# A change to a kernel

A Trainium2 kernel in raw Bass. Each change is traced through the code before it is run; then its result is given, and at the end why.

## The inputs

The reference program's inputs, by name, type and shape:

~~~text
L0_attn_hidden_states: float32 [2, 512, 512]
L0_attn_w_q: float32 [512, 4096]
L0_attn_w_k: float32 [512, 1024]
L0_attn_w_v: float32 [512, 1024]
L0_attn_w_o: float32 [4096, 512]
L0_ffn_codebook: float32 [8192, 8]
L0_ffn_idx_gate: int32 [1376, 64]
L0_ffn_idx_up: int32 [1376, 64]
L0_ffn_idx_down: int32 [512, 172]
L1_attn_qkv_w: float32 [12288, 512]
L1_attn_out_w: float32 [512, 4096]
L1_attn_gate_w: float32 [4096, 512]
L1_attn_norm_w: float32 [4096]
L1_ffn_w_gate: int32 [1376, 512]
L1_ffn_w_up: int32 [1376, 512]
L1_ffn_w_down: int32 [512, 1376]
L1_ffn_scale_gate: float32 []
L1_ffn_scale_up: float32 []
L1_ffn_scale_down: float32 []
~~~

## The kernel

This version passes the check below. Parts that the changes do not touch are left out, as marked.

~~~python
from contextlib import ExitStack
import concourse.bass as bass
from concourse import mybir
F32 = mybir.dt.float32
F32R = mybir.dt.float32r
I32 = mybir.dt.int32
BF16 = mybir.dt.bfloat16
F16 = mybir.dt.float16
AX = mybir.AxisListType
U32 = mybir.dt.uint32
ALU = mybir.AluOpType
ACT = mybir.ActivationFunctionType
P = 128
TOK = 1024
SEQ = 512
TILES = TOK // P
D = 512
KB = D // P
# ... lines 19 to 21 left out
FF = 1376
FT = (FF + P - 1) // P
# ... lines 24 to 31 left out
PIECES = [(0, [(0, q) for q in range(4)]),
# ... lines 33 to 35 left out
S_AT = [(2, 256), (2, 0), (1, 0), (0, 0)]
# ... lines 37 to 105 left out
def build(nc, x, w_q, w_k, w_v, w_o, codebook, idx, qkv_w, out_w, gate_w, norm_w, decay,
          wf_gate, wf_up, wf_down, scales, out, wdram, phases="ABCD"):
    ctx = ExitStack()
    with ctx:
        def sb(name, shape, dt=F32):
            return ctx.enter_context(nc.sbuf_tensor(name, shape, dt))
        def sem(name):
            return ctx.enter_context(nc.semaphore(name))
        acc = sb("acc", [P, TILES, D])
        x_hi = sb("x_hi", [P, KB, TOK], F32R)
        x_lo = sb("x_lo", [P, KB, TOK], F32R)
        identity = sb("identity", [P, P])
        mask = sb("mask", [P, SEQ])
        eps = sb("eps", [P, 1])
# ... lines 120 to 128 left out
        stats = sb("stats", [P, TILES, 6])
        mean_var = sb("mean_var", [P, TILES, 2])
        deviation = sb("deviation", [P, TILES])
        rstd = sb("rstd", [P, TILES])
        banks = [ctx.enter_context(nc.psum_tensor(f"bank{i}", [P, 512], F32)) for i in range(8)]
        def arenas(name, r_cols, f_cols, h_cols=0):
            stack = ExitStack()
            def cutter(arena, total):
                at = [0]
# ... lines 138 to 152 left out
            if h_cols:
                halves = [stack.enter_context(nc.sbuf_tensor(f"{t}_{name}", [P, h_cols], dt))
                          for t, dt in (("bf16", BF16), ("fp16", F16))]
                return cutter(rounded, r_cols), cutter(plain, f_cols), [cutter(h, h_cols) for h in halves], stack.close
            return cutter(rounded, r_cols), cutter(plain, f_cols), stack.close
        consts_ready = sem("consts_ready")
        may_load = sem("may_load")
# ... lines 160 to 218 stand in the diff
                    for i in range(TILES):
# ... lines 220 to 230 stand in the diff
            e.dma_start(codes_at[:, k, :].bitcast(I32), idx[bass.ts(t, 1), k, :, :].rearrange("a p c -> (a p) c")
                        ).then_inc(loaded[k], 16)
        def start_sync(e):
            if "B" in phases:
                load_idx(e, 0, 0, first_idx_loaded)
                load_idx(e, 1, 0, first_idx_loaded)
            e.dma_start(acc[:], x.rearrange("(t p) d -> p t d", p=P)).then_inc(x_loaded, 16)
        const_step = sem("const_step")
        zeroed = sem("zeroed")
        def start_vector(e):
            e.memset(identity[:], 0.0).then_inc(zeroed, 1)
            e.memset(mask[:], 0.0).then_inc(zeroed, 1)
            e.memset(eps[:], EPS).then_inc(zeroed, 1)
            e.memset(stats[:, 0, 0:1], 0.0).then_inc(zeroed, 1)
        def start_gpsimd(e):
            e.wait_ge(zeroed, 4)
            e.affine_select(out=identity[:], in_=identity[:], compare_op=ALU.not_equal, fill=1.0, base=0,
# ... lines 248 to 253 left out
                   allow_small_or_imprecise_dtypes=True).then_inc(const_step, 1)
            e.wait_ge(const_step, 4)
            e.memset(stats[:, 0, 0:1], 0.0).then_inc(consts_ready, 1)
# ... lines 257 to 263 stand in the diff
            return e.matmul(out_ap, l_lo, r_hi, start=False, stop=stop)
        if "A" in phases:
            cut_r, cut_f, close = arenas("a", 27136, 8736)
            W_SHAPE = {"k": (KB, P), "v": (KB, P), "q": (KB, GROUP * P), "o": (GROUP, D)}
# ... lines 268 to 271 left out
            v_hi, v_lo = cut_r(TILES, P), cut_r(TILES, P)
# ... lines 273 to 289 left out
            w_loaded = {k: sem(f"w{k}_loaded") for k in "kvqo"}
            w_hi_done = {k: sem(f"w{k}_hi_done") for k in "kvqo"}
            w_ready = {k: sem(f"w{k}_ready") for k in "kvqo"}
            unit_made, unit_hi, unit_out = sem("unit_made"), sem("unit_hi"), sem("unit_out")
            scores_made, masked, neg_done = sem("scores_made"), sem("masked"), sem("neg_done")
            exp_done, inv_done, probs_ready = sem("exp_done"), sem("inv_done"), sem("probs_ready")
            t_made, t_hi, t_out = sem("t_made"), sem("t_hi"), sem("t_out")
            pv_made, pv_hi, pv_out = sem("pv_made"), sem("pv_hi"), sem("pv_out")
            S_BANK, T_BANK, O_BANK, U_BANK = 0, 3, 5, 6
# ... lines 299 to 335 left out
            def a_tensor(e):
# ... lines 337 to 365 left out
                def run(g, first, last, tail=False):
                    for item, seen, base, plan, n in where(g, first, last, tail):
                        k = item[0]
                        if cnt.kind(item) == "unit":
                            u = seen["unit"]
                            if not (first and u <= 2):
                                e.wait_ge(unit_out, base["unit"] + u - 2)
# ... lines 373 to 378 left out
                            if k == "X":
                                e.wait_ge(unit_out, unit_number(plan, base, ("V", item[1])))
# ... lines 381 to 386 left out
                        elif k == "S":
                            s = item[1]
                            b = s // GROUP
                            e.wait_ge(unit_out, unit_number(plan, base, ("Q", s)))
                            if not (first and s == 0):
                                e.wait_ge(masked, (g * 8 + s) * QT)
                            for q in range(QT):
                                bank, at = S_AT[q]
# ... lines 395 to 412 left out
                        elif k == "PV":
# ... lines 414 to 417 left out
                            if piece == 0:
                                if s == 0:
                                    e.wait_ge(unit_out, unit_number(plan, base, ("X", 1)))
# ... lines 421 to 432 left out
            def a_scalar(e):
# ... lines 434 to 446 left out
                def run(g, first, last, tail=False):
                    for item, seen, base, plan, n in where(g, first, last, tail):
                        k = item[0]
                        if k in ("K", "Q", "X"):
# ... lines 451 to 453 left out
                            if k == "K":
# ... lines 455 to 457 left out
                                e.activation(k_hi[:, r], bank[:], ACT.Copy).then_inc(unit_hi, 1)
                            elif k == "Q":
# ... lines 460 to 462 left out
                                e.activation(q_hi[:, s % 2, :], bank[:], ACT.Copy, scale=SCALE).then_inc(unit_hi, 1)
                            else:
# ... lines 465 to 467 left out
                                e.activation(v_hi[:, r, :], bank[:].rearrange("p (a b) -> p a b", b=P),
                                             ACT.Copy).then_inc(unit_hi, 1)
                        elif k == "E":
# ... lines 471 to 473 left out
                            for q in range(QT):
                                c = slice(P_AT[q], P_AT[q] + (q + 1) * P)
                                e.activation(probs[:, s % 2, c], probs[:, s % 2, c], ACT.Exp,
                                             bias=neg_max[:, s % 2, q:q + 1],
                                             accum_out=row_sum[:, s % 2, q:q + 1]).then_inc(exp_done, 1)
                        elif k == "T":
                            s, piece = item[1:]
                            G = g - 1 if s == 7 else g
                            at, blocks = PIECES[piece]
# ... lines 483 to 486 left out
                            e.activation(pt_hi[:, at:at + w], banks[T_BANK + (3 * s + piece) % 2][:, 0:w],
                                         ACT.Copy).then_inc(t_hi, 1)
                        elif k == "PV" and item[2] == 2:
# ... lines 490 to 496 left out
                            e.activation(at_hi[:, b, h, :], banks[O_BANK][:], ACT.Copy).then_inc(pv_hi, 1)
# ... lines 498 to 504 left out
            def a_vector(e):
                def prep(k, g, part):
                    e.wait_ge(w_hi_done[k], g * W_PARTS[k] + part + 1)
                    e.tensor_tensor(w_part(w_lo[k], k, part), w_part(stage[k], k, part),
                                    w_part(w_hi[k], k, part).bitcast(F32), ALU.subtract).then_inc(w_ready[k], 1)
                def run(g, first, last, tail=False):
                    n_hi = 0
                    for item, seen, base, plan, n in where(g, first, last, tail):
                        k = item[0]
                        if k == "V":
                            e.wait_ge(unit_made, base["unit"] + seen["unit"])
                            e.tensor_copy(v_whole[:, item[1], :], banks[U_BANK + (seen["unit"] - 1) % 2][:]
                                          ).then_inc(unit_out, 1)
                        elif k in ("K", "Q", "X"):
# ... lines 519 to 521 left out
                            if k == "K":
                                r = slice(item[1] * SEQ, (item[1] + 1) * SEQ)
                                e.tensor_tensor(k_lo[:, r], bank[:], k_hi[:, r].bitcast(F32),
                                                ALU.subtract).then_inc(unit_out, 1)
                            elif k == "Q":
                                s = item[1]
                                e.scalar_tensor_tensor(out=q_lo[:, s % 2, :], in0=bank[:], scalar=SCALE,
                                                       in1=q_hi[:, s % 2, :].bitcast(F32), op0=ALU.mult,
                                                       op1=ALU.subtract).then_inc(unit_out, 1)
                            else:
                                r = slice(item[1] * 4, item[1] * 4 + 4)
                                e.tensor_tensor(v_lo[:, r, :], bank[:].rearrange("p (a b) -> p a b", b=P),
                                                v_hi[:, r, :].bitcast(F32), ALU.subtract).then_inc(unit_out, 1)
                        elif k == "O":
                            t = item[1] * 4 + item[2]
                            e.wait_ge(unit_made, base["unit"] + seen["unit"])
                            e.tensor_tensor(acc[:, t, :], acc[:, t, :], banks[U_BANK + (seen["unit"] - 1) % 2][:],
                                            ALU.add).then_inc(unit_out, 1)
                        elif k == "S":
# ... lines 541 to 546 left out
                            for q in range(QT):
                                bank, at = S_AT[q]
# ... lines 549 to 553 left out
                            e.tensor_scalar(neg_max[:, s % 2, :], row_max[:, s % 2, :], -1.0, None,
                                            ALU.mult).then_inc(neg_done, 1)
                        elif k == "N":
# ... lines 557 to 559 left out
                            e.reciprocal(row_inv[:, s % 2, :], row_sum[:, s % 2, :]).then_inc(inv_done, 1)
# ... lines 561 to 566 left out
                        elif k == "T":
                            s, piece = item[1:]
                            G = g - 1 if s == 7 else g
                            at, blocks = PIECES[piece]
                            w = len(blocks) * P
                            e.wait_ge(t_hi, (G * 8 + s) * 3 + piece + 1)
                            e.tensor_tensor(pt_lo[:, at:at + w], banks[T_BANK + (3 * s + piece) % 2][:, 0:w],
                                            pt_hi[:, at:at + w].bitcast(F32), ALU.subtract).then_inc(t_out, 1)
                        elif k == "PV" and item[2] == 2:
# ... lines 576 to 579 left out
                            e.tensor_tensor(at_lo[:, b, h, :], banks[O_BANK][:], at_hi[:, b, h, :].bitcast(F32),
                                            ALU.subtract).then_inc(pv_out, 1)
                        elif k == "W":
# ... lines 583 to 588 left out
                run(KV_HEADS, False, False, True)
            engines["sync"].append(a_sync)
            engines["scalar"].append(a_scalar)
# ... lines 592 to 599 stand in the diff
            N_CODES = D // CODE
            paced = sem("paced")
            IN_FLIGHT = 8
            def gather_gpsimd(e):
# ... lines 604 to 607 left out
                def body(t, first, last):
                    m = FLAST if last else P
                    for k in range(2):
# ... lines 611 to 618 left out
                        for c in range(N_CODES):
                            if c == 0:
                                e.tensor_tensor(pool_pace[:, k:k + 1], eps[0:1, :], eps[0:1, :],
                                                ALU.add).then_inc(paced, 1)
# ... lines 623 to 625 left out
                            if c == IN_FLIGHT:
# ... lines 627 to 630 left out
                                elif not first:
# ... lines 632 to 634 left out
                        write(1, t)
                body(0, True, False)
                with e.Fori(1, FT - 1) as t:
# ... lines 638 to 644 stand in the diff
                cut_r, cut_f, close = arenas(name, 10240, 5120)
            g_hi, g_lo = cut_r(2, KB, P), cut_r(2, KB, P)
            u_hi, u_lo = cut_r(2, KB, P), cut_r(2, KB, P)
            d_hi, d_lo = cut_r(2, D), cut_r(2, D)
            h_hi, h_lo = cut_r(2, TOK), cut_r(2, TOK)
            stage = [cut_f(3, D), cut_f(3, D)]
            gate = cut_f(2, SEQ)
            inner = cut_f(2, SEQ)
            if coded:
# ... lines 654 to 668 left out
                pick = {k: sem(f"pick_{k}") for k in
# ... lines 670 to 672 left out
            G_BANK, U_BANK, D_BANK, T_BANK, D_RING = 0, 2, 4, 6, 4
            s = {k: sem(f"{name}_{k}") for k in
# ... lines 675 to 686 left out
            def is_int(t, v):
                return isinstance(t, int) and t == v
            def late(n, k):
                return not isinstance(n, int) or n >= k
            def sync(e):
                def load(t, par, m):
                    rows = t * P if isinstance(t, int) else e.snap(t * P)
                    tiles2 = t * 2 if isinstance(t, int) else e.snap(t * 2)
                    now = t if isinstance(t, int) else e.snap(t)
                    whole_tiles, left, so_far = (v if isinstance(t, int) else e.snap(v) for v in
                                                 ((t + 1) * 16, (t - 1) * 3, t * per_load))
# ... lines 698 to 704 stand in the diff
                        for k in range(1 if is_int(t, FT - 1) else 2):
                            e.wait_ge(written[k], whole_tiles)
                        e.sem_inc(may_load, 1)
                    if not (isinstance(t, int) and t < 2):
                        e.wait_ge(s["w_made"] if coded else s["w_ready"], left)
# ... lines 710 to 716 stand in the diff
                        n = 1 if is_int(t, FT - 1) else 2
                        e.dma_start(stage[par][:, 0:n, :], wdram[bass.ds(tiles2, n), :, :].rearrange("k p c -> p k c")
                                    ).then_inc(done, 16)
                        if is_int(t, FT - 1):
# ... lines 721 to 723 left out
                    for k, w in enumerate((wf_gate, wf_up)):
                        e.dma_start(stage[par][:, k, :].rearrange("p (a b) -> p a b", a=KB)[:, :, 0:m].bitcast(I32),
                                    w.rearrange("(c p) n -> p c n", p=P)[:, :, bass.ds(rows, m)]).then_inc(done, 16)
                    e.dma_start(stage[par][0:m, 2, :].bitcast(I32), wf_down[bass.ds(rows, m), :]).then_inc(done, 16)
# ... lines 728 to 734 stand in the diff
            per_load = 16 if coded else 48
            def dest(k, par, lo):
                return {0: (g_hi, g_lo), 1: (u_hi, u_lo), 2: (d_hi, d_lo)}[k][lo][:, par]
# ... lines 738 to 741 left out
            def source(k, par, m):
                b = banks[T_BANK + (par + k) % 2][:] if coded else stage[par][:, k, :].bitcast(I32)
                return width(k, m, b if k == 2 else b.rearrange("p (a b) -> p a b", a=KB))
# ... lines 745 to 750 left out
            def tensor(e):
                def turn(k, t, par, m):
# ... lines 753 to 758 left out
                    if k < 2 and late(t, 2):
                        e.wait_ge(s["down_out"], (t if is_int(t, FT - 1) else t - 1) * TILES)
# ... lines 761 to 809 left out
                def up(t, par, m, half, matrices=(0, 1)):
                    r = slice(half * SEQ, (half + 1) * SEQ)
                    for k in matrices:
                        hi, lo, bank, made, out_ = ((g_hi, g_lo, G_BANK, "g_made", "silu_done"),
# ... lines 814 to 818 left out
                        if not coded and not is_int(t, 0):
                            e.wait_ge(s[out_], t * 2 + half - 1)
# ... lines 821 to 824 left out
                def down_tile(t, par, m, i):
                    if i == 0:
                        e.wait_ge(s["w_ready"], t * 3 + 3)
                    if i == 0 or (is_int(t, FT - 1) and i == TILES // 2):
                        e.wait_ge(s["h_ready"], t * 2 + (1 if is_int(t, FT - 1) and i == 0 else 2))
                    if coded and i == T_BANK - D_BANK:
                        e.wait_ge(s["w_ready"], t * 3 + (3 if isinstance(t, int) and t >= FT - 2 else 6))
                    if not (is_int(t, 0) and i < D_RING):
                        e.wait_ge(s["down_out"], t * TILES + i + 1 - D_RING)
                    r = slice(i * P, (i + 1) * P)
                    three(e, banks[D_BANK + i % D_RING][:], h_hi[0:m, par, r], h_lo[0:m, par, r], d_hi[0:m, par, :],
                          d_lo[0:m, par, :], True, True).then_inc(s["down_made"], 1)
# ... lines 837 to 839 left out
                def body(t, par, m):
                    nxt = next_of(t, par, m)
                    if coded and not nxt:
                        up(t, par, m, 0, (0,))
                        up(t, par, m, 1, (0,))
                        turn(1, t, par, m)
                        turn(2, t, par, m)
                        up(t, par, m, 0, (1,))
                        up(t, par, m, 1, (1,))
                        return
# ... lines 850 to 862 stand in the diff
            def scalar(e):
                def part(k, t, par, m):
                    if coded:
                        e.wait_ge(s["w_made"], t * 3 + k + 1)
                    elif k == 0:
                        e.wait_ge(s["loaded"], (t + 1) * per_load)
                    if not (isinstance(t, int) and t < 2):
                        if k < 2:
                            e.wait_ge(s["u_made"], (t - 1) * 2)
                        else:
                            e.wait_ge(s["down_made"], (t - 1) * TILES)
                    e.activation(width(k, m, dest(k, par, 0)), source(k, par, m), ACT.Copy,
                                 scale=1.0 if coded else scale_of(k, m)).then_inc(s["w_hi_done"], 1)
                def silu(t, par, m, half):
                    e.wait_ge(s["g_made"], t * 2 + half + 1)
                    if not is_int(t, 0):
                        e.wait_ge(s["inner_done"], t * 2 + half - 1)
                    e.activation(gate[0:m, half, :], banks[G_BANK + half][0:m, :], ACT.Silu).then_inc(s["silu_done"], 1)
                def high(t, par, m, half):
                    e.wait_ge(s["inner_done"], t * 2 + half + 1)
                    if not (isinstance(t, int) and t < 2):
                        e.wait_ge(s["down_made"], (t - 1) * TILES)
                    r = slice(half * SEQ, (half + 1) * SEQ)
                    e.activation(h_hi[0:m, par, r], inner[0:m, half, :], ACT.Copy).then_inc(s["h_hi_done"], 1)
# ... lines 887 to 893 left out
                def body(t, par, m):
# ... lines 895 to 916 left out
                    if nxt and coded:
                        spread_copies(nxt[0], range(2, ROUNDS))
                        part(0, *nxt)
                        if not is_int(nxt[0], FT - 1):
                            part(1, *nxt)
                    elif nxt:
                        part(2, *nxt)
                e.wait_ge(ready, 1)
                if not coded:
                    e.wait_ge(s["scales_loaded"], 16)
                else:
# ... lines 928 to 934 stand in the diff
                    e.scalar_tensor_tensor(out=width(k, m, dest(k, par, 1)), in0=source(k, par, m),
                                           scalar=1.0 if coded else scale_of(k, m),
                                           in1=width(k, m, dest(k, par, 0)).bitcast(F32), op0=ALU.mult,
                                           op1=ALU.subtract).then_inc(s["w_ready"], 1)
                def mult(t, par, m, half):
                    e.wait_ge(s["silu_done"], t * 2 + half + 1)
                    e.wait_ge(s["u_made"], t * 2 + half + 1)
                    if not is_int(t, 0):
                        e.wait_ge(s["h_ready"], t * 2 + half - 1)
                    e.tensor_tensor(inner[0:m, half, :], gate[0:m, half, :], banks[U_BANK + half][0:m, :],
                                    ALU.mult).then_inc(s["inner_done"], 1)
                def low(t, par, m, half):
                    r = slice(half * SEQ, (half + 1) * SEQ)
# ... lines 948 to 960 stand in the diff
                    for n in range(3):
                        flat = parts[n].rearrange("p a b -> p (a b)")
                        e.tensor_copy(flat, left).then_inc(pick["book_part"], 1)
                        e.wait_ge(pick["book_part"], 2 * n + 1)
                        if n < 2:
                            e.tensor_tensor(rest[:, n, :], left, flat, ALU.subtract).then_inc(pick["book_part"], 1)
# ... lines 967 to 983 left out
                def gather(t, par, lows=None):
# ... lines 985 to 992 left out
                    def take(q):
# ... lines 994 to 1003 left out
                        e.tensor_reduce(down_rows[:, q * w:(q + 1) * w].rearrange("p (g k) -> p g k", g=ROUND),
                                        masked_f[:, q % 2, :].rearrange("p (g l k) -> p g k l", g=ROUND, l=LO),
                                        AX.X, ALU.add).then_inc(pick["reduced"], 1)
                    for q in range(2):
                        hot(q)
                        if lows is not None:
# ... lines 1010 to 1016 stand in the diff
                        if q >= ROUNDS - 2 and not is_int(t, FT - 1):
                            part(q - (ROUNDS - 2), t, par, P)
                    if is_int(t, FT - 1):
                        add(t - 1)
                        part(0, t, par, P)
                def body(t, par, m):
                    nxt = next_of(t, par, m)
                    if nxt and coded:
# ... lines 1025 to 1047 left out
                    if not is_int(t, 0):
                        add(t - 1)
                    if nxt:
                        part(2, *nxt)
                if coded:
                    e.tensor_copy(identity_h, identity[:])
                    split_book()
                    split_codes(0)
                    gather(0, 0)
# ... lines 1057 to 1073 stand in the diff
            cut_r, cut_f, close = arenas("c", 14848, 13600)
            LIN = "kqvgo"
            c_stage = {k: cut_f(KB, P) for k in "kqvg"} | {"o": cut_f(D)}
            c_hi = {k: cut_r(KB, P) for k in "kqvg"} | {"o": cut_r(D)}
            c_lo = {k: cut_r(KB, P) for k in "kqvg"} | {"o": cut_r(D)}
            gate_f = cut_f(2, SEQ)
            whole = {k: cut_f(SEQ) for k in "kqv"}
            k_h, k_l, q_h, q_l = (cut_r(2, SEQ) for _ in range(4))
# ... lines 1082 to 1086 left out
            proj = cut_f(TILES, D)
            dec_stage, dec = cut_f(SEQ + 2), cut_f(SEQ + 2)
            rms, rms_inv, ones = cut_f(TILES), cut_f(TILES), cut_f(2)
# ... lines 1090 to 1092 left out
            c = {k: sem(f"c_{k}") for k in
# ... lines 1094 to 1097 left out
            c_loaded = {k: sem(f"c_w{k}_loaded") for k in LIN}
            c_hi_done = {k: sem(f"c_w{k}_hi_done") for k in LIN}
            c_ready = {k: sem(f"c_w{k}_ready") for k in LIN}
# ... lines 1101 to 1108 left out
            def c_sync(e):
# ... lines 1110 to 1118 left out
                }
                def load(h):
                    now = h if isinstance(h, int) else e.snap(h)
# ... lines 1122 to 1128 stand in the diff
                        e.wait_ge(c["dec_ready"], now)
                        e.sem_inc(may_load, 1)
                    e.dma_start(dec_stage[:, 0:SEQ], decay[bass.ds(now, 1), :, :].rearrange("a p n -> (a p) n")
# ... lines 1132 to 1137 left out
            def c_tensor(e):
                def chunk(j):
                    return slice(j * P, (j + 1) * P)
                def unit(k, n, b, h):
# ... lines 1142 to 1144 left out
                    if late(n * 4 + i, 2):
                        e.wait_ge(c["unit_out"], n * 4 + i - 1)
# ... lines 1147 to 1151 left out
                def turn_values(m):
                    e.wait_ge(c["unit_out"], m * 4 + 3)
# ... lines 1154 to 1167 left out
                def values(m):
# ... lines 1169 to 1173 left out
                    for j in range(CHUNKS):
                        cols = slice(PT_AT[j], PT_AT[j] + (QT - j) * P)
# ... lines 1176 to 1178 left out
                def out_tile(o, head, p, i):
                    if i == 0:
                        e.wait_ge(c["y_ready"], o + 1)
                        e.wait_ge(c_ready["o"], head + 1)
                    if late(o * 4 + i, 1):
# ... lines 1184 to 1189 stand in the diff
                        turn_values(m)
# ... lines 1191 to 1196 stand in the diff
                            scores(m, 1 - b)
                        if attend and k == "v":
                            values(m)
# ... lines 1200 to 1206 stand in the diff
                e.wait_ge(c["sq_done"], STEPS)
                for i in range(TILES):
# ... lines 1209 to 1211 left out
            def c_scalar(e):
                def prep(k, h):
# ... lines 1214 to 1219 left out
                    e.activation(c_hi[k], c_stage[k], ACT.Copy).then_inc(c_hi_done[k], 1)
                def unit(k, n, b):
# ... lines 1222 to 1230 left out
                    e.activation(dst, banks[U + i % 2][:], ACT.Sigmoid if k == "g" else ACT.Silu
                                 ).then_inc(c["unit_out"], 1)
                    if k in "kq":
                        hi = {"k": k_h, "q": q_h}[k][:, b, :]
                        e.wait_ge(c["unit_out"], n * 4 + i + 1)
                        if late(n, 2):
                            e.wait_ge(c["s_made"], (n - 1) * 3)
                        e.activation(hi, dst, ACT.Copy).then_inc(c["part_hi"], 1)
                def values_high(m):
# ... lines 1240 to 1242 left out
                    e.activation(v_h, banks[V_B][:].rearrange("p (a b) -> p a b", a=CHUNKS),
                                 ACT.Copy).then_inc(c["v_hi"], 1)
                def scores_high(m):
                    for i, (at, w, blocks) in enumerate(S_PIECES):
# ... lines 1247 to 1249 left out
                        e.activation(s_h[:, at:at + w], s_f[:, at:at + w], ACT.Copy).then_inc(c["s_hi"], 1)
# ... lines 1251 to 1255 left out
                def out_high(m, p):
# ... lines 1257 to 1259 left out
                    e.activation(y_h[:, p, :], y_f, ACT.Copy).then_inc(c["y_hi"], 1)
# ... lines 1261 to 1287 left out
                    step(h, 0, h * 2, True, not first, first, last)
                    step(h, 1, h * 2 + 1, True, True, first, last)
# ... lines 1290 to 1295 stand in the diff
                e.activation(rms, banks[U][:, 0:2 * TILES:2], ACT.Sqrt, bias=eps[:],
                             scale=1.0 / (HEADS * P)).then_inc(c["rms_sqrt"], 1)
            def c_vector(e):
                def low(k, n, b):
                    i = "kq".index(k)
                    hi = {"k": k_h, "q": q_h}[k][:, b, :]
                    lo = {"k": k_l, "q": q_l}[k][:, b, :]
                    e.wait_ge(c["part_hi"], n * 2 + i + 1)
                    e.tensor_tensor(lo, whole[k], hi.bitcast(F32), ALU.subtract).then_inc(c["part_ready"], 1)
                def values_low(m):
                    e.wait_ge(c["v_hi"], m + 1)
                    e.tensor_tensor(v_l, banks[V_B][:].rearrange("p (a b) -> p a b", a=CHUNKS), v_h.bitcast(F32),
                                    ALU.subtract).then_inc(c["v_ready"], 1)
                def scores_scaled(m):
                    for i, (at, w, blocks) in enumerate(S_PIECES):
# ... lines 1311 to 1313 left out
                        for j, col in blocks:
                            n = SEQ - j * P
                            e.tensor_tensor(s_f[:, at + col:at + col + n], banks[S_B + i][:, col:col + n],
                                            dec[:, 0:n], ALU.mult).then_inc(c["s_scaled"], 1)
                def scores_low(m):
                    for i, (at, w, blocks) in enumerate(S_PIECES):
                        e.wait_ge(c["s_hi"], m * 3 + i + 1)
                        e.tensor_tensor(s_l[:, at:at + w], s_f[:, at:at + w], s_h[:, at:at + w].bitcast(F32),
                                        ALU.subtract).then_inc(c["s_ready"], 1)
                def outputs(m, p):
                    e.wait_ge(c["squared"], m + 1)
                    e.wait_ge(c["unit_out"], m * 4 + 4)
                    e.scalar_tensor_tensor(out=y_f, in0=banks[Y_B][:], scalar=weight, in1=gate_f[:, p, :],
                                           op0=ALU.mult, op1=ALU.mult).then_inc(c["y_done"], 1)
                    e.wait_ge(c["y_hi"], m + 1)
                    e.tensor_tensor(y_l[:, p, :], y_f, y_h[:, p, :].bitcast(F32),
                                    ALU.subtract).then_inc(c["y_ready"], 1)
                def add(o, p, i):
                    e.wait_ge(c["o_made"], o * 4 + i + 1)
                    t = p * 4 + i
                    e.tensor_tensor(proj[:, t, :], proj[:, t, :], banks[O_B][:], ALU.add).then_inc(c["o_added"], 1)
                def step(h, b, n, units, attend, project):
# ... lines 1336 to 1349 left out
                    if units:
                        low("q", n, b)
                    if project:
                        add(o, b, 2)
                    if attend:
                        outputs(m, 1 - b)
                    if project:
                        add(o, b, 3)
                def body(h, first, last):
                    step(h, 0, h * 2, True, not first, not first)
# ... lines 1360 to 1365 stand in the diff
                e.wait_ge(c["rms_sqrt"], 1)
# ... lines 1367 to 1375 stand in the diff
                    e.tensor_tensor(c_lo[k], c_stage[k], c_hi[k].bitcast(F32), ALU.subtract).then_inc(c_ready[k], 1)
                def decays(h):
# ... lines 1378 to 1380 left out
                    e.tensor_tensor(dec[:, 0:SEQ + 1], dec_stage[:, 0:SEQ + 1], ones[:, 0:1].to_broadcast([P, SEQ + 1]),
                                    ALU.mult).then_inc(c["dec_ready"], 1)
                def square_sum(m, p):
                    e.wait_ge(c["squared"], m + 1)
                    e.tensor_tensor(sum_sq[:, p, :], sum_sq[:, p, :], square, ALU.add).then_inc(c["sq_done"], 1)
                def body(h, first, last):
                    if not first:
                        low("g", h)
                        square_sum(h * 2 - 1, 1)
                    decays(h)
                    if not last:
                        low("k", h + 1)
                        low("q", h + 1)
                    square_sum(h * 2, 0)
# ... lines 1395 to 1401 stand in the diff
                e.wait_ge(c["zeroed"], 1)
                for k in "kqvg":
                    low(k, 0)
                heads(e, body)
                square_sum(STEPS - 1, 1)
            engines["sync"].append(c_sync)
            engines["scalar"].append(c_scalar)
# ... lines 1409 to 1419 stand in the diff
                f(e)
        @block.gpsimd
        def _(e):
# ... lines 1423 to 1425 left out
        def _(e):
# ... lines 1427 to 1429 left out
        def _(e):
# ... lines 1431 to 1433 left out
        def _(e):
# ... lines 1435 to 1478 left out
~~~

## The check

Each version is built for the chip and then run in the instruction-level simulator with its race detector on. The run must end, and the outputs must be finite and agree with the reference within bounds. A version can fail by a data race, a semaphore race, a deadlock, NaN or inf, wrong values, a read of memory that it has not written, or a refusal by the build. The simulator fills memory that was never written with NaN and refuses most reads of bytes that still belong to an earlier tile.

## Change 1, to the kernel above

~~~diff
--- before.py
+++ after.py
@@ -160,59 +160,96 @@
         x_loaded = sem("x_loaded")
         block = ctx.enter_context(nc.Block())
         engines = {k: [] for k in ("sync", "gpsimd", "scalar", "vector", "tensor")}
-        def norm_stage(n, ready_waits, normalise, turn, store=None):
-            stat = sem(f"stat{n}")
-            dev = sem(f"dev{n}")
-            rs = sem(f"rs{n}")
-            normed = sem(f"normed{n}")
-            turned = sem(f"turned{n}")
-            hi = sem(f"x_hi_done{n}")
-            lo = sem(f"x_ready{n}")
+        def norm_stage(n, finish, finished, normalise, turn, turn_bank=0, split_turns=False, store=None):
+            HALF = TILES // 2
+            halves = [range(HALF), range(HALF, TILES)]
+            if normalise:
+                stat, aggregated, dev, rs, normed = (sem(f"{k}{n}") for k in ("stat", "aggregated", "dev", "rs", "normed"))
+            if turn:
+                turned, hi, lo = (sem(f"{k}{n}") for k in ("turned", "x_hi_done", "x_ready"))
+            def low_of(e, i):
+                e.wait_ge(hi, i + 1)
+                at = slice(i * P, (i + 1) * P)
+                e.tensor_tensor(x_lo[:, :, at], banks[turn_bank + i % 2][:].rearrange("p (a b) -> p a b", a=KB),
+                                x_hi[:, :, at].bitcast(F32), ALU.subtract).then_inc(lo, 1)
+            def lows_of_second_half(e):
+                for i in halves[1]:
+                    low_of(e, i)
             def vector(e):
-                ready_waits(e)
-                if normalise:
-                    for i in range(TILES):
-                        e.bn_stats(stats[:, i, :], acc[:, i, :]).then_inc(stat, 1)
-                    for i in range(TILES):
+                def stats_of(i):
+                    finished(e, i)
+                    e.bn_stats(stats[:, i, :], acc[:, i, :]).then_inc(stat, 1)
+                def aggregate(half):
+                    for i in halves[half]:
                         e.wait_ge(stat, i + 1)
-                        e.bn_aggr(mean_var[:, i, :], stats[:, i, :]).then_inc(stat, 1)
-                    e.wait_ge(dev, 1)
-                    e.reciprocal(rstd[:], deviation[:]).then_inc(rs, 1)
-                    e.wait_ge(rs, 1)
-                    for i in range(TILES):
+                        e.bn_aggr(mean_var[:, i, :], stats[:, i, :]).then_inc(aggregated, 1)
+                def normalised(half):
+                    at = slice(half * HALF, (half + 1) * HALF)
+                    e.wait_ge(dev, half + 1)
+                    e.reciprocal(rstd[:, at], deviation[:, at]).then_inc(rs, 1)
+                    e.wait_ge(rs, half + 1)
+                    for i in halves[half]:
                         e.tensor_scalar(acc[:, i, :], acc[:, i, :], mean_var[:, i, 0:1], rstd[:, i:i + 1],
                                         ALU.subtract, ALU.mult).then_inc(normed, 1)
-                if turn:
-                    for i in range(TILES):
-                        e.wait_ge(hi, i + 1)
-                        at = slice(i * P, (i + 1) * P)
-                        e.tensor_tensor(x_lo[:, :, at], banks[i % 2][:].rearrange("p (a b) -> p a b", a=KB),
-                                        x_hi[:, :, at].bitcast(F32), ALU.subtract).then_inc(lo, 1)
+                def low(i):
+                    if turn:
+                        low_of(e, i)
+                if normalise:
+                    for i in range(HALF + 1):
+                        finish(e, i)
+                        if i:
+                            stats_of(i - 1)
+                    aggregate(0)
+                    finish(e, HALF + 1)
+                    stats_of(HALF)
+                    normalised(0)
+                    for i in range(HALF + 2, TILES):
+                        finish(e, i)
+                        stats_of(i - 1)
+                    stats_of(TILES - 1)
+                    low(0)
+                    aggregate(1)
+                    for i in range(1, HALF):
+                        low(i)
+                    normalised(1)
+                else:
+                    for i in halves[0]:
+                        low(i)
+                if turn and not split_turns:
+                    lows_of_second_half(e)
+            def highs(e, half):
+                for i in halves[half]:
+                    e.wait_ge(turned, i + 1)
+                    at = slice(i * P, (i + 1) * P)
+                    e.activation(x_hi[:, :, at], banks[turn_bank + i % 2][:].rearrange("p (a b) -> p a b", a=KB),
+                                 ACT.Copy).then_inc(hi, 1)
             def scalar(e):
-                if normalise:
-                    e.wait_ge(stat, 2 * TILES)
-                    e.activation(deviation[:], mean_var[:, :, 1], ACT.Sqrt, bias=eps[:]).then_inc(dev, 1)
-                if turn:
-                    for i in range(TILES):
-                        e.wait_ge(turned, i + 1)
-                        at = slice(i * P, (i + 1) * P)
-                        e.activation(x_hi[:, :, at], banks[i % 2][:].rearrange("p (a b) -> p a b", a=KB),
-                                     ACT.Copy).then_inc(hi, 1)
+                for half in range(2):
+                    if normalise:
+                        at = slice(half * HALF, (half + 1) * HALF)
+                        e.wait_ge(aggregated, (half + 1) * HALF)
+                        e.activation(deviation[:, at], mean_var[:, at, 1], ACT.Sqrt, bias=eps[:]).then_inc(dev, 1)
+                    if turn and not (half and split_turns):
+                        highs(e, half)
+            def turns(e, half):
+                for i in halves[half]:
+                    if normalise:
+                        e.wait_ge(normed, i + 1)
+                    if i >= 2:
+                        e.wait_ge(lo, i - 1)
+                    for c in range(KB):
+                        t = e.transpose(banks[turn_bank + i % 2][:, c * P:(c + 1) * P], acc[:, i, c * P:(c + 1) * P],
+                                        identity[:])
+                    t.then_inc(turned, 1)
             def tensor(e):
                 if not turn:
                     return
                 if not normalise:
                     e.wait_ge(consts_ready, 1)
                     e.wait_ge(x_loaded, 16)
-                for i in range(TILES):
-                    if normalise:
-                        e.wait_ge(normed, i + 1)
-                    if i >= 2:
-                        e.wait_ge(lo, i - 1)
-                    for c in range(KB):
-                        t = e.transpose(banks[i % 2][:, c * P:(c + 1) * P], acc[:, i, c * P:(c + 1) * P],
-                                        identity[:])
-                    t.then_inc(turned, 1)
+                turns(e, 0)
+                if not split_turns:
+                    turns(e, 1)
             def sync(e):
                 if store is not None:
                     stored = sem("stored")
@@ -220,11 +257,21 @@
                         e.wait_ge(normed, i + 1)
                         e.dma_start(store[i * P:(i + 1) * P, :], acc[:, i, :]).then_inc(stored, 16)
                     e.wait_ge(stored, 16 * TILES)
+            def second_half(e, engine):
+                if split_turns:
+                    if engine == "tensor":
+                        turns(e, 1)
+                    elif engine == "scalar":
+                        highs(e, 1)
+                    else:
+                        lows_of_second_half(e)
+                if engine == "tensor":
+                    e.wait_ge(lo, TILES)
             engines["vector"].append(vector)
             engines["scalar"].append(scalar)
             engines["tensor"].append(tensor)
             engines["sync"].append(sync)
-            return lo
+            return (lo, second_half) if turn else (None, None)
         idx_loaded = [sem(f"idx_loaded{k}") for k in range(2)]
         first_idx_loaded = [sem(f"first_idx_loaded{k}") for k in range(2)]
         def load_idx(e, k, t, loaded):
@@ -257,7 +304,7 @@
         engines["sync"].append(start_sync)
         engines["gpsimd"].append(start_gpsimd)
         engines["vector"].append(start_vector)
-        x0_ready = norm_stage(0, lambda e: None, False, True)
+        x0_ready, _ = norm_stage(0, None, None, False, True)
         def three(e, out_ap, l_hi, l_lo, r_hi, r_lo, start, stop):
             e.matmul(out_ap, l_hi, r_hi, start=start, stop=False)
             e.matmul(out_ap, l_hi, r_lo, start=False, stop=False)
@@ -592,8 +639,8 @@
             engines["vector"].append(a_vector)
             engines["tensor"].append(a_tensor)
             a_units = cnt.base(KV_HEADS, "unit") + 4
-            x1_ready = norm_stage(1, lambda e: e.wait_ge(unit_out, a_units), True, "B" in phases,
-                                 out if "B" not in phases else None)
+            x1_ready, second_half1 = norm_stage(1, lambda e, i: None, lambda e, i: e.wait_ge(unit_out, a_units), True,
+                                                "B" in phases, store=out if "B" not in phases else None)
         if "B" in phases:
             gathered = [sem(f"gathered{k}") for k in range(2)]
             written = [sem(f"written{k}") for k in range(2)]
@@ -638,7 +685,7 @@
                     body(t, False, False)
                 body(FT - 1, False, True)
             engines["gpsimd"].append(gather_gpsimd)
-        def mlp(name, ready, coded):
+        def mlp(name, ready, second_half, arena_left, coded):
             if coded:
                 cut_r, cut_f, (cut_b, cut_h), close = arenas(name, 10240, 9600, 6200)
             else:
@@ -698,7 +745,7 @@
                     if coded:
                         if not is_int(t, 0):
                             e.wait_ge(pick["codes_ready"], now)
-                        e.wait_ge(ready, 1)
+                        arena_left(e)
                         e.sem_inc(may_load, 1)
                         e.dma_start(codes_d.bitcast(I32), idx[bass.ds(now, 1), 2, :, :].rearrange("a p c -> (a p) c")
                                     ).then_inc(pick["codes_loaded"], 16)
@@ -710,7 +757,7 @@
                         e.sem_inc(may_load, 1)
                     if not is_int(t, 0):
                         e.wait_ge(s["loaded"], so_far)
-                    e.wait_ge(ready, 1)
+                    arena_left(e)
                     e.sem_inc(may_load, 1)
                     done = s["loaded"]
                     if coded:
@@ -728,7 +775,7 @@
                 if not coded:
                     e.dma_start(scale_sb[:], scales.to_broadcast([P, 3])).then_inc(s["scales_loaded"], 16)
                 else:
-                    e.wait_ge(ready, 1)
+                    arena_left(e)
                     e.dma_start(book, codebook.rearrange("(b p l) k -> p b (l k)", p=P, l=LO)
                                 ).then_inc(pick["book_loaded"], 16)
                 tiles(e, load)
@@ -850,13 +897,16 @@
                     up(t, par, m, 0)
                     if coded:
                         turn(2, t, par, m)
+                    elif is_int(t, 0):
+                        second_half(e, "tensor")
                     up(t, par, m, 1)
                     if coded and nxt:
                         gather(*nxt[0:2])
                     elif not is_int(t, 0):
                         down(t - 1, 1 - par, P)
-                e.wait_ge(ready, TILES)
+                e.wait_ge(ready, TILES // 2)
                 if coded:
+                    second_half(e, "tensor")
                     gather(0, 0)
                 tiles(e, body)
                 down(FT - 1, 0, FLAST)
@@ -928,7 +978,12 @@
                     spread_copies(0, range(ROUNDS))
                 for k in range(2 if coded else 3):
                     part(k, 0, 0, P)
+                second_half(e, "scalar")
                 tiles(e, body)
+            def add_tile(e, t, i):
+                e.wait_ge(s["down_made"], t * TILES + i + 1)
+                e.tensor_tensor(acc[:, i, :], acc[:, i, :], banks[D_BANK + i % D_RING][:],
+                                ALU.add).then_inc(s["down_out"], 1)
             def vector(e):
                 def part(k, t, par, m):
                     e.wait_ge(s["w_hi_done"], t * 3 + k + 1)
@@ -948,13 +1003,9 @@
                     e.wait_ge(s["h_hi_done"], t * 2 + half + 1)
                     e.tensor_tensor(h_lo[0:m, par, r], inner[0:m, half, :], h_hi[0:m, par, r].bitcast(F32),
                                     ALU.subtract).then_inc(s["h_ready"], 1)
-                def add_tile(t, i):
-                    e.wait_ge(s["down_made"], t * TILES + i + 1)
-                    e.tensor_tensor(acc[:, i, :], acc[:, i, :], banks[D_BANK + i % D_RING][:],
-                                    ALU.add).then_inc(s["down_out"], 1)
                 def add(t):
                     for i in range(TILES):
-                        add_tile(t, i)
+                        add_tile(e, t, i)
                 def split_book():
                     left = book.rearrange("p a b -> p (a b)")
                     e.wait_ge(pick["book_loaded"], 16)
@@ -1010,7 +1061,7 @@
                             lows(q)
                     for q in range(ROUNDS):
                         if late(t, 2) and q < TILES:
-                            add_tile(t - 2, q)
+                            add_tile(e, t - 2, q)
                         take(q)
                         if q + 2 < ROUNDS:
                             hot(q + 2)
@@ -1057,17 +1108,21 @@
                 else:
                     for k in range(3):
                         part(k, 0, 0, P)
+                second_half(e, "vector")
                 tiles(e, body)
-                add(FT - 1)
             engines["sync"].append(sync)
             engines["scalar"].append(scalar)
             engines["vector"].append(vector)
             engines["tensor"].append(tensor)
-            return s["down_out"]
+            return (lambda e, i: add_tile(e, FT - 1, i),
+                    lambda e, i: e.wait_ge(s["down_out"], (FT - 1) * TILES + i + 1), s["down_made"])
         if "B" in phases:
-            coded_out = mlp("code", x1_ready, True)
-            x2_ready = norm_stage(2, lambda e: e.wait_ge(coded_out, FT * TILES), True, "C" in phases,
-                                  out if "C" not in phases else None)
+            finish, finished, down_made = mlp("code", x1_ready, second_half1,
+                                   lambda e: e.wait_ge(unit_out, a_units), True)
+            def arena_left(e):
+                e.wait_ge(down_made, FT * TILES)
+            x2_ready, second_half2 = norm_stage(2, finish, finished, True, "C" in phases, turn_bank=2, split_turns=True,
+                                                store=out if "C" not in phases else None)
         if "C" in phases:
             STEPS = 2 * HEADS
             CHUNKS = SEQ // P
@@ -1122,7 +1177,7 @@
                     for k in "kqvgo":
                         if late(h, 1):
                             e.wait_ge(c_ready[k], now)
-                        e.wait_ge(x2_ready, 1)
+                        arena_left(e)
                         e.sem_inc(may_load, 1)
                         e.dma_start(c_stage[k], src[k](now)).then_inc(c_loaded[k], 16)
                     if late(h, 1):
@@ -1184,6 +1239,8 @@
                         e.wait_ge(c["o_added"], o * 4 + i)
                     three(e, banks[O_B][:], y_h[:, p, chunk(i)], y_l[:, p, chunk(i)], c_hi["o"], c_lo["o"],
                           True, True).then_inc(c["o_made"], 1)
+                def is_first(n):
+                    return isinstance(n, int) and n == 0
                 def step(h, b, units, n, attend, project):
                     m, o = n - 1, n - 2
                     if attend:
@@ -1191,6 +1248,8 @@
                     for k, i in (("k", 0), ("q", 1), ("v", 2), ("g", 3)):
                         if units:
                             unit(k, n, b, h)
+                        if is_first(n) and k == "k":
+                            second_half2(e, "tensor")
                         if project:
                             out_tile(o, h - 1, b, i)
                         if attend and k == "k":
@@ -1200,7 +1259,7 @@
                 def body(h, first, last):
                     step(h, 0, True, h * 2, not first, not first)
                     step(h, 1, True, h * 2 + 1, True, not first)
-                e.wait_ge(x2_ready, TILES)
+                e.wait_ge(x2_ready, TILES // 2)
                 heads(e, body)
                 step(HEADS, 0, False, STEPS, True, True)
                 step(HEADS, 1, False, STEPS + 1, False, True)
@@ -1290,6 +1349,7 @@
                 e.wait_ge(x2_ready, 1)
                 for k in "kqvg":
                     prep(k, 0)
+                second_half2(e, "scalar")
                 heads(e, body)
                 step(HEADS, 0, STEPS, False, True, False, True)
                 e.wait_ge(c["rms_made"], 1)
@@ -1360,6 +1420,7 @@
                     step(h, 1, h * 2 + 1, True, True, not first)
                 e.wait_ge(x2_ready, 1)
                 e.wait_ge(c["zeroed"], 1)
+                second_half2(e, "vector")
                 heads(e, body)
                 step(HEADS, 0, STEPS, False, True, True)
                 step(HEADS, 1, STEPS + 1, False, False, True)
@@ -1367,9 +1428,9 @@
                 e.reciprocal(rms_inv, rms).then_inc(c["rms_ready"], 1)
                 e.wait_ge(c["rms_ready"], 1)
                 e.wait_ge(c["o_added"], STEPS * 4)
-                for t in range(TILES):
-                    e.scalar_tensor_tensor(out=acc[:, t, :], in0=proj[:, t, :], scalar=rms_inv[:, t:t + 1],
-                                           in1=acc[:, t, :], op0=ALU.mult, op1=ALU.add).then_inc(c["rms_used"], 1)
+            def add_projection(e, t):
+                e.scalar_tensor_tensor(out=acc[:, t, :], in0=proj[:, t, :], scalar=rms_inv[:, t:t + 1],
+                                       in1=acc[:, t, :], op0=ALU.mult, op1=ALU.add).then_inc(c["rms_used"], 1)
             def c_gpsimd(e):
                 def low(k, h):
                     e.wait_ge(c_hi_done[k], h + 1)
@@ -1395,7 +1456,7 @@
                     if not last:
                         low("v", h + 1)
                     low("o", h)
-                e.wait_ge(x2_ready, 1)
+                arena_left(e)
                 e.memset(proj, 0.0)
                 e.memset(sum_sq, 0.0)
                 e.memset(ones, 1.0).then_inc(c["zeroed"], 1)
@@ -1409,11 +1470,13 @@
             engines["vector"].append(c_vector)
             engines["tensor"].append(c_tensor)
             engines["gpsimd"].append(c_gpsimd)
-            x3_ready = norm_stage(3, lambda e: e.wait_ge(c["rms_used"], TILES), True, "D" in phases,
-                                  out if "D" not in phases else None)
+            x3_ready, second_half3 = norm_stage(3, add_projection, lambda e, i: e.wait_ge(c["rms_used"], i + 1), True,
+                                                "D" in phases, turn_bank=6, split_turns=True,
+                                                store=out if "D" not in phases else None)
         if "D" in phases:
-            whole_out = mlp("int", x3_ready, False)
-            norm_stage(4, lambda e: e.wait_ge(whole_out, FT * TILES), True, False, out)
+            finish, finished, down_made = mlp("int", x3_ready, second_half3,
+                                   lambda e: e.wait_ge(c["rms_used"], TILES), False)
+            norm_stage(4, finish, finished, True, False, store=out)
         @block.sync
         def _(e):
             for f in engines["sync"]:
~~~

### Trace

1. Hunks in order.
- `norm_stage` rewritten: two halves, a new semaphore `aggregated`, new parameters `turn_bank`, `split_turns` and per-tile `finish`/`finished`. It touches `acc`, `stats`, `mean_var`, `deviation`, `rstd`, `x_hi`, `x_lo`.
- It now returns `(lo, second_half)`, and `second_half` ends on tensor with `wait_ge(lo, TILES)`.
- Stage 0 call: `finish` and `finished` are None.
- Stage 1 call: waits for `unit_out` at `a_units` in `finished`.
- `mlp` takes `second_half` and `arena_left`; its sync waits become `arena_left(e)`; its tensor waits `TILES // 2`.
- `add_tile` moves out of `vector`; the last `add` becomes `finish`. `mlp` returns two lambdas and `s["down_made"]`.
- Phase B: unpacks `finish, finished, down_made`, defines `arena_left`; stage 2 uses `turn_bank=2`.
- Phase C: sync and gpsimd use `arena_left`; tensor, scalar and vector call `second_half2`; the final projection becomes `add_projection`.
- Phase D: unpacks `finish, finished, down_made` again; stage 3 uses `turn_bank=6`; stage 4 does not turn.

2. Stage 0: does a None get called? `normalise` is False, so the `else` branch runs `low(0..3)`, then `lows_of_second_half`. Scalar runs `highs` 0 and 1. Tensor `turns(e, 0)` and `turns(e, 1)` keep `if i >= 2: wait_ge(lo, i - 1)`. Bank i%2 is rewritten only after its `lo` subtraction. `finish` is never touched.

3. Normalising stage on vector, HALF = 4. Trips: finish 0; finish 1, stats 0; ... finish 4, stats 3. Then `aggregate(0)`, finish 5, stats 4, `normalised(0)`, finish 6, stats 5, finish 7, stats 6, stats 7, `low(0)`, `aggregate(1)`, `low(1..3)`, `normalised(1)`. Each tile gets one finish and one stats. `stat` reaches 8 and `aggregated` reaches 8. Scalar needs `aggregated` 4 for half 0, and `aggregate(0)` precedes the wait for `dev` 1, so no cycle there. Every `bn_stats` of tile i follows `finished(e, i)`, which supplies a same-engine wait, one of the cures that the Trainium skill's VectorE page names for a read after write. `tensor_scalar` over tile i in `normalised(0)` comes after `stat` i+1 was awaited in `aggregate`.

4. Do turns and lows cycle? Tensor i=2 needs `lo` 1 from `low(0)`, which needs `hi` 1, needing `turned` 1, needing `normed` 1, given by `normalised(0)` earlier. Tensor i=3 needs `lo` 2, from `low(1)`; that needs `hi` 2, which needs only tensor i=1. Scalar's `highs(0)` finishes once `turned` is 4, then its second Sqrt has `aggregated` 8. For i=4, `normed` 5 needs `dev` 2, which follows. It progresses.

5. The down ring at stage 2: tensor tile i at t = FT-1 waits `down_out` at `t * TILES + i + 1 - 4`. FT = ceil(1376/128) = 11, so t = 10 and tile 7 needs 84. Vector's finish 0..3 gives 81..84 without needing tile 7. Finish 5 needs `down_made` 86, whose tensor wait is `down_out` 82. All downs are issued before the stage's turns on the tensor queue, so finish never waits behind a turn.

6. Banks: stage 2 turns use banks 2 and 3, the mlp's `U_BANK` pair, read last by vector `mult`; the turn waits `normed`, a later vector instruction on an in-order queue with `inner_done` also consumed by scalar before the downs. Stage 1 turns use 0 and 1, and the coded tensor body waits `lo` 8 through `second_half(e, "tensor")` before using `G_BANK`. These close.

7. Arena reuse at A to B: `arena_left` is the lambda on `unit_out` at `a_units`, received as the `mlp` parameter of that name. Inside `mlp` the parameter shadows anything outer. `unit_out` and `a_units` are assigned once in the printed lines. The threshold counts the last output unit, as the old norm wait did. The left-out A lines could hold another arena reader, but no printed one outlasts it.

8. Arena reuse at B to C: which semaphore does `arena_left(e)` wait on in `c_sync` and `c_gpsimd`? The definition is
`def arena_left(e): e.wait_ge(down_made, FT * TILES)`.
It has no default argument, so `down_made` is a free variable of `build`, looked up when called. When is it called? `c_sync` and `c_gpsimd` are only put in lists: `engines["sync"].append(c_sync)`. They run in `@block.sync def _(e): for f in engines["sync"]: f(e)`, which stands after the phase D code.

9. What is `down_made` by then? Phase D, with the default `phases="ABCD"`, executes `finish, finished, down_made = mlp("int", x3_ready, second_half3, ...)` in the same function. So the name is rebound to the int mlp's `s["down_made"]`. The semaphores differ because `s` is made with `sem(f"{name}_{k}")` inside each `mlp` call. `finish` and `finished` are rebound too, but stage 2 took their values as arguments, and each lambda closes over its own `mlp`'s `s` and `add_tile`; those are unaffected.

10. Follow it. `c_gpsimd` starts with a wait for int `down_made` >= 11 * 8 = 88. Only then does it do `memset(ones, 1.0).then_inc(c["zeroed"], 1)`. `c_vector` waits `c["zeroed"]` 1 before `second_half2` and its heads. `c_sync` likewise stops at `arena_left(e)` before the first `c_stage` DMA, so `c_loaded` stays 0 and scalar's `prep` produces no weights. Tensor's C units cannot finish without them, so the tensor queue never reaches D's `down_tile`, the sole incrementer of int `down_made`. Its value stays 0. A closed cycle: C needs D's downs, which sit behind C on the tensor queue.

11. Remaining places. Phase D's `arena_left` is a parameter lambda on `c["rms_used"]` at 8; `c` in `build` is a dictionary, and `for c in range(KB)` in `turns` is local, so that closes. `rms_used` is incremented by `add_projection`, called eight times as `finish` in stage 3. Stage 3's turns use banks 6 and 7 while `second_half(e, "tensor")` sits between up halves in the int body at t=0, before any down uses them. Stage 4 has `turn` False, so `turned` and `lo` are not referenced and `(None, None)` is discarded.

12. Weighing: the printed A and B paths and stage 2's first half show no earlier fault. The late-bound `down_made` is certain on every schedule, with no operand or space issue visible before it. The forecast is that the run stops in phase C with sync and gpsimd waiting for the int mlp's `down_made` to reach 88, and all other engines stuck behind them.

Verdict before the run: it deadlocks (chance of passing: 3 in 100).

### Result

The version deadlocked.

~~~text
DeadlockException: Deadlock detected!
simulate(): machine quiescent with 44 timeline(s) still parked — deadlock:
  core 0 I-16260: parked on SemWait { wait: SyncWait { sync_type: semaphore, id: 221, ant_name: Some("c_wk_ready"), wait_mode: sem_ge_imm, wait_value: Some(1), wait_reg: None }, receive_overhead_ns: 29 }
  core 0 I-1644: parked on SemWait { wait: SyncWait { sync_type: semaphore, id: 244, ant_name: Some("int_down_made"), wait_mode: sem_ge_imm, wait_value: Some(88), wait_reg: None }, receive_overhead_ns: 35 }
~~~

## Trying a fix

Steps 8 to 10 found it: the late-bound `down_made` explains `int_down_made` (id 244) awaited at 88 and `c_wk_ready` (id 221) at 1. Only two of 44 parked entries are shown. Binding the coded semaphore at `arena_left`'s definition mends both callers.

~~~diff
--- before.py
+++ after.py
@@ -1120,5 +1120,5 @@
             finish, finished, down_made = mlp("code", x1_ready, second_half1,
                                    lambda e: e.wait_ge(unit_out, a_units), True)
-            def arena_left(e):
+            def arena_left(e, down_made=down_made):
                 e.wait_ge(down_made, FT * TILES)
             x2_ready, second_half2 = norm_stage(2, finish, finished, True, "C" in phases, turn_bank=2, split_turns=True,
~~~

The default fixes the coded mlp's semaphore before phase D rebinds the name, so 88 is reached by downs issued ahead of phase C on the tensor queue. Weights load and `zeroed` rises. No count or space changes. What remains is a fault the deadlock hid in phases C and D: the bank pairs of the split turns rest partly on left-out lines, while the printed waits close. Passing is much likelier than not. Chance of passing: 88 in 100.

The patched version passed the check.

The pass confirms that binding `down_made` in `arena_left`'s default cures the deadlock; the patched version was not run on a chip. No order is added and none of the change is given up. The rebinding in phase D stays but is harmless, since `arena_left` now reads its own default argument, evaluated at the definition. The printed lines show no other place to mend. The pass covers the split turns only together with the rest; no run tested a hunk alone.

## Why change 1 failed

Python looks up a nested function's free variable at the call, while a default argument is evaluated at the definition. Before the change `c_sync` and `c_gpsimd` waited on `x2_ready`, and the two mlp results had separate names, `coded_out` and `whole_out`. The wait is part of the program, so a chip would hang too: the Trainium skill's "Debugging Trainium Hangs" lists unsatisfiable semaphore waits as a cause. Not run on a chip.

The trace in hindsight. The forecast was right, and by the true cause. Steps 8 to 10 decide it and hold. Step 5's 84, 86 and 82 recount. The message does not name the engines of its parked waits, so step 12's "sync and gpsimd" follows from the code. Step 7 rested partly on left-out A lines ("no printed one outlasts it"). The failing run settles only the deadlock. The patched version keeps the new halves, turn banks and A-to-B wait, so the simulator accepts the orders of steps 3 to 7 and 11; for the chip they stay not run.

To carry over. When a nested function reads a name of an enclosing function and is called only later, as here when the engine lists are emitted, look for every assignment to that name that runs before the call, and check which object, such as a semaphore, the name holds then.
